# A change to a kernel

A Trainium2 kernel in raw Bass. Each change is traced through the code before it is run; then its result is given, and at the end why.

## The inputs

From the reference program:

~~~python
kernel_name = 'mk_xattn_ffn_d2_seqx_r8_e2f99d'
~~~

The reference program's inputs, by name, type and shape:

~~~text
x: float32 [4, 256, 256]
ctx_2048: float32 [4, 256, 256]
mask_BxS2_if1: int32 [4, 256]
L0_xattn_w_q: float32 [256, 256]
L0_xattn_w_k: float32 [64, 256]
L0_xattn_w_v: float32 [64, 256]
L0_xattn_w_o: float32 [256, 256]
L0_xattn_b_o: float32 [256]
L0_ffn_w1: float32 [704, 256]
L0_ffn_w2: float32 [704, 256]
L0_ffn_w3: float32 [256, 704]
L1_xattn_wq: float32 [256, 2048]
L1_xattn_wk: float32 [256, 512]
L1_xattn_wv: float32 [256, 512]
L1_xattn_wo: float32 [2048, 256]
L1_xattn_wk_ctx: float32 [256, 512]
L1_xattn_wv_ctx: float32 [256, 512]
L1_xattn_q_norm_w: float32 [128]
L1_xattn_k_norm_w: float32 [128]
L1_ffn_expert_wealth: float32 [8]
L1_ffn_conf_W: float32 [8, 256]
L1_ffn_conf_b: float32 [8]
L1_ffn_base_gate: float32 [256, 896]
L1_ffn_base_up: float32 [256, 896]
L1_ffn_base_down: float32 [896, 256]
L1_ffn_gate_A: float32 [8, 256, 64]
L1_ffn_gate_B: float32 [8, 64, 896]
L1_ffn_up_A: float32 [8, 256, 64]
L1_ffn_up_B: float32 [8, 64, 896]
L1_ffn_down_A: float32 [8, 896, 64]
L1_ffn_down_B: float32 [8, 64, 256]
~~~

## The kernel

This version passes the check below. Parts that the changes do not touch are left out, as marked.

~~~python
import numpy as np
import concourse.bass as bass
from concourse import mybir
from contextlib import ExitStack
F32 = mybir.dt.float32
BF16 = mybir.dt.bfloat16
I32 = mybir.dt.int32
ALU = mybir.AluOpType
ACT = mybir.ActivationFunctionType
AX = mybir.AxisListType
ds = bass.ds
P = 128
B, S, D = 4, 256, 256
NT = B * S // P
TB = S // P
# ... lines 16 to 32 left out
MT1 = HID1 // P
# ... lines 34 to 36 left out
class Chain:
    def __init__(self, eng, sem, i, per, start=0):
        self.eng, self.sem, self.i, self.per, self.start, self.k = eng, sem, i, per, start, 0
    def add(self, ins):
        ins.then_inc(self.sem, 1)
        self.k += 1
    def wait(self):
        self.eng.wait_ge(self.sem, self.i * self.per + self.start + self.k)
    def link(self, ins):
        self.add(ins)
        self.wait()
# ... lines 48 to 51 left out
    def done(self, n=None):
        assert self.k == (self.per if n is None else n), f"{self.sem}: the body adds {self.k}"
# ... lines 54 to 57 left out
class Program:
# ... lines 59 to 61 left out
    def sb(self, name, shape, dt=F32, ctx=None):
        return (ctx or self.top).enter_context(self.nc.sbuf_tensor(name, shape, dt))
# ... lines 64 to 68 left out
        if dt == BF16:
            v = v.bitcast(BF16)
        names = "abcd"[:len(shape)]
        return v.rearrange(f"p ({' '.join(names)}) -> p {' '.join(names)}", **dict(zip(names, shape)))
    def ps(self, name, shape, ctx, dt=F32):
# ... lines 74 to 93 stand in the diff
            chain.add(ins)
def split_weights(p, g, chunks, raw):
    def load(n):
        src, hi, lo, view = chunks[n - first]
        g.dma_start(view(raw[:, n % 2, :]), src).then_inc(p.weight_in[n % 2], 16)
        g.dma_start(hi, src).then_inc(p.weight_in[n % 2], 16)
    first, last = p.split, p.split + len(chunks)
    load(first)
    for n in range(first, last):
        src, hi, lo, view = chunks[n - first]
        if n + 1 < last:
# ... lines 105 to 108 left out
        g.tensor_tensor(lo, view(raw[:, n % 2, :]), hi, ALU.subtract).then_inc(p.weight_split, 1)
    g.wait_ge(p.weight_split, last)
    p.split = last
def setup(p):
    nc, a = p.nc, p.a
    p.X = p.sb("X", [P, NT, D])
    p.identf = p.sb("identf", [P, P])
# ... lines 116 to 124 stand in the diff
    p.split = 0
    p.room = p.sb("room", [P, ROOM // 4])
    p.used = 0
    p.CTS = p.carve([2, KD, B * S])
# ... lines 129 to 136 left out
def first_attention(p):
    nc, a = p.nc, p.a
    with ExitStack() as c:
        sb = lambda n, s, dt=F32: p.sb(n, s, dt, c)
# ... lines 141 to 143 left out
        Vaug = sb("Vaug", [P, NT, G0, 32])
# ... lines 145 to 151 left out
        with ExitStack() as c1:
            CT = p.sb("CT", [P, KD, B * S], F32, c1)
            wk = p.sb("wk0", [P, KD, G0 * HD0], F32, c1)
            wv = p.sb("wv0", [P, KD, G0 * HD0], F32, c1)
            mask_i = p.sb("mask_i", [P, NT], I32, c1)
            mask_r = p.sb("mask_r", [1, B * S], I32, c1)
            valid = p.sb("valid", [P, NT], F32, c1)
            pad_row = p.sb("pad_row", [1, B * S], BF16, c1)
# ... lines 160 to 168 stand in the diff
            (s_x, s_wq, s_wo, s_ct, s_wk, s_m, s_eng, s_v, s_k, s_khi, s_kr, s_kout, s_kin, s_rows, s_zero,
             s_valid, s_va, s_dch, s_cts, s_var, s_sd, s_rstd, s_xn, s_tr, s_xT, s_q, s_qhi, s_qr, s_qp, s_qout, s_qinA, s_qinB, s_qinC) = \
                p.sems(c1, "x0 wq0 wo0 ct0 wk0 m0 eng0 v0 k0 khi0 kr0 kout0 kin0 rows0 zero0 valid0 va0 dch0 cts0 "
                           "var0 sd0 rstd0 xn0 tr0 xT0 q0 qhi0 qr0 qp0 qout0 qinA0 qinB0 qinC0")
# ... lines 173 to 177 left out
            with nc.Block() as block:
                @block.sync
                def _(sp):
# ... lines 181 to 193 left out
                    with sp.Fori(0, B) as b:
                        sp.wait_ge(s_qp, b * 2 + 2)
                        sp.dma_start(q_scr[:, :, :, ds(b * S, S)].rearrange("a h p t -> p (a h) t"),
                                     qp[:, :, :, ds(b, 1), :].rearrange("p a h o t -> p (a h) (o t)")).then_inc(s_qout, 16)
# ... lines 198 to 202 left out
                def _(act):
                    act.dma_start(p.X[:, :, :], a["x"].rearrange("(t p) d -> p t d", p=P)).then_inc(s_x, 16)
# ... lines 205 to 208 left out
                    act.wait_ge(s_var, 1)
                    act.activation(rstd[:, 0, :], mv[:, :, 1], ACT.Sqrt, bias=p.eps[:, 0:1]).then_inc(s_sd, 1)
# ... lines 211 to 213 left out
                    def turned(b):
                        act.wait_ge(s_tr, b + 1)
                        act.activation(xT[:, :, :], bank[4][:, :].rearrange("p (k n) -> p k n", k=KD), ACT.Copy).then_inc(s_xT, 1)
                    def body(b, nxt):
                        act.wait_ge(s_q, b + 1)
                        act.activation(qp[:, 0, :, ds(b, 1), :].rearrange("p h o n -> p h (o n)"), bank[5][:, :].rearrange("p (h n) -> p h n", h=2),
                                       ACT.Copy, scale=HD0 ** -0.5).then_inc(s_qhi, 1)
                        if nxt is not None:
# ... lines 222 to 229 left out
                def _(g):
                    g.memset(p.eps[:, 0:1], 1e-5).then_inc(s_eng, 1)
                    g.memset(p.eps[:, 1:2], HD1 * 1e-6).then_inc(s_eng, 1)
                    g.memset(p.eps[:, 2:3], 1e-6).then_inc(s_eng, 1)
# ... lines 234 to 258 left out
                def _(v):
# ... lines 260 to 262 left out
                    for t in range(NT):
                        v.bn_stats(stats[:, t, :], p.X[:, t, :]).then_inc(s_dch, 1)
                    v.wait_ge(s_dch, NT)
                    for t in range(NT):
                        v.bn_aggr(mv[:, t, :], stats[:, t, :]).then_inc(s_var if t == NT - 1 else s_dch, 1)
                    v.memset(Vaug[:, :, :, :], 0.0).then_inc(s_dch, 1)
                    v.wait_ge(s_m, 32)
                    v.tensor_scalar(pad_row[:, :], mask_r[:, :], 0.0, NEG, ALU.is_equal, ALU.mult).then_inc(s_valid, 1)
                    v.tensor_scalar(valid[:, :], mask_i[:, :], 0.0, None, ALU.not_equal).then_inc(s_dch, 1)
                    v.wait_ge(s_sd, 1)
                    v.reciprocal(rstd[:, 1, :], rstd[:, 0, :]).then_inc(s_rstd, 1)
                    for n in range(2):
                        cols = slice(n * 512, (n + 1) * 512)
                        v.wait_ge(s_khi, n + 1)
                        v.tensor_tensor(kr[:, n, :], bank[2 + n][0:64, :], kp[:, 0, cols], ALU.subtract).then_inc(s_kr, 1)
# ... lines 278 to 280 left out
                        v.tensor_tensor(kp[:, 2, cols], kr[:, n, :], kp[:, 1, cols], ALU.subtract).then_inc(s_kr, 1)
                    v.wait_ge(s_dch, 2 * NT + 1)
                    v.wait_ge(s_v, 1)
                    v.tensor_tensor(Vaug[:, :, :, 0:8], bank[0][:, :].rearrange("p (t g d) -> p t g d", t=NT, g=G0),
                                    valid[:, :].rearrange("p (t a b) -> p t a b", a=1, b=1).broadcast_to([P, NT, G0, 8]),
                                    ALU.mult).then_inc(s_va, 1)
                    v.tensor_copy(Vaug[:, :, :, 8:9], valid[:, :].rearrange("p (t a b) -> p t a b", a=1, b=1).broadcast_to([P, NT, G0, 1])).then_inc(s_va, 1)
                    v.wait_ge(s_rstd, 1)
                    def normed(b):
                        for t in range(TB):
                            one = lambda r: r[:, ds(2 * b + t, 1), :].rearrange("p o n -> p (o n)")
                            v.tensor_scalar(p.xn[:, t, :], one(p.X), mv[:, ds(2 * b + t, 1), 0:1].rearrange("p a o -> p (a o)"),
                                            rstd[:, 1, ds(2 * b + t, 1)], ALU.subtract, ALU.mult).then_inc(s_xn, 1)
                    def body(b, nxt):
                        if nxt is not None:
                            v.wait_ge(s_tr, b + 1)
# ... lines 297 to 300 left out
                        v.scalar_tensor_tensor(qr[:, :, :], psq, HD0 ** -0.5, part(0), ALU.mult, ALU.subtract).then_inc(s_qr, 1)
# ... lines 302 to 304 left out
                        v.tensor_tensor(part(2), qr[:, :, :], part(1), ALU.subtract).then_inc(s_qp, 1)
# ... lines 306 to 311 left out
                    v.tensor_tensor(p.CTS[:, 1, :, :], CT[:, :, :], p.CTS[:, 0, :, :], ALU.subtract).then_inc(s_cts, 1)
                @block.tensor
                def _(pe):
# ... lines 315 to 328 left out
                    def turn(b):
                        pe.wait_ge(s_xn, b * TB + TB)
# ... lines 331 to 333 left out
                        mm.then_inc(s_tr, 1)
# ... lines 335 to 346 left out
        with ExitStack() as c2:
# ... lines 348 to 358 left out
            with nc.Block() as block:
# ... lines 360 to 409 left out
                def _(v):
                    def maxima(b, n):
                        h, j = n // HALF, n % HALF
                        for i in range(3):
                            v.wait_ge(s_a, b * 3 * NG + 3 * n + i + 1)
                            if i == 0:
                                v.tensor_reduce(NM[:, :, 0, h, j, :].rearrange("p e q -> p q e"),
                                                bank[3][:, :].rearrange("p (q e n) -> p q e n", q=2, e=2), AX.X, ALU.max, negate=True).then_inc(s_fa, 1)
                            else:
                                v.tensor_reduce(NM[:, :, 1, h, j, i - 1], bank[3 + i][:, :].rearrange("p (e n) -> p e n", e=2),
                                                AX.X, ALU.max, negate=True).then_inc(s_fa, 1)
                    def normalise(b, h, ch):
                        v.wait_ge(s_t, b * 2 + h + 1)
                        for qb in range(TB):
                            T = bank[6 + qb][:, :].rearrange("p (m d) -> p m d", d=32)
                            ch.link(v.reciprocal(rinv[:, qb, :], T[:, :, 8]))
                            v.tensor_tensor(AO[:, qb, h * P:(h + 1) * P].rearrange("p (m d) -> p m d", d=8), T[:, :, 0:8],
                                            rinv[:, qb, :].rearrange("p (m o) -> p m o", o=1).broadcast_to([P, 16, 8]), ALU.mult).then_inc(s_ao, 1)
                    def body(b, nxt):
                        ch = Chain(v, s_dch, b, 4)
                        v.tensor_copy(VS[:, :, :, :, :].rearrange("p h k j d -> p k h (j d)"),
                                      Vaug[:, ds(2 * b, 2), :, :].rearrange("p k (h j) d -> p k h (j d)", h=2)).then_inc(s_vs, 1)
# ... lines 432 to 438 left out
                        v.tensor_tensor(x, bank[7][:, :].rearrange("p (t d) -> p t d", t=TB), x, ALU.add).then_inc(s_xr, 1)
# ... lines 440 to 445 left out
                def _(pe):
                    def maxima(b, n):
# ... lines 448 to 458 left out
                        for pp in range(2):
# ... lines 460 to 464 left out
                            q = Qst[:, h, 2 * j + pp, ds(b, 1), P:S].rearrange("p o n -> p (o n)")
                            pe.matmul(o[:, :], q, Kst[:, :, h, j, ds(b, 1), :].rearrange("p e o n -> p (e o) n"), start=True, stop=False)
# ... lines 467 to 472 left out
                    def scores(b, n):
                        h, j = n // HALF, n % HALF
                        qs = Qst[:, h, 2 * j:2 * j + 2, ds(b, 1), :].rearrange("p j o n -> p (j o) n")
                        for e in range(2):
                            if n >= 1:
                                pe.wait_ge(s_e, b * 3 * NG + 3 * n - 2 + e)
                            pe.matmul(bank[e][:, :], Kst[:, e, h, j, ds(b, 1), 0:P].rearrange("p o n -> p (o n)"), qs, start=True, stop=False)
# ... lines 480 to 484 left out
                        for e in range(2):
                            mm = pe.matmul(bank[2][:, e * S:(e + 1) * S], Kst[:, e, h, j, ds(b, 1), P:S].rearrange("p o n -> p (o n)"),
# ... lines 487 to 522 left out
                    def body(b, nxt):
                        pe.wait_ge(s_ndma, b * 64 + 64)
                        fill = iter(range(NG))
                        def between():
                            if nxt is not None:
# ... lines 528 to 539 left out
                        if nxt is not None:
                            turn_maxima(nxt)
                        output(b)
                    for n in range(NG):
                        maxima(0, n)
# ... lines 545 to 551 stand in the diff
        sb = lambda n, s, dt=F32: p.sb(n, s, dt, c)
        W12 = sb("W12", [P, KD, 2 * HID0], BF16)
        W3 = sb("W3", [P, HT0, D], BF16)
        mean = sb("mean", [P, 3])
        inv = sb("inv", [P, 3])
        w12, w3 = p.w12, p.w3
        with ExitStack() as c1:
            asum = p.sb("asum", [P, 3], F32, c1)
            ones = p.sb("ones", [P, P], F32, c1)
            tot = p.ps("tot", [P, 512], c1)
            (s_d, s_sum, s_tot, s_mean) = p.sems(c1, "d4 sum4 tot4 mean4")
            def ternary(eng, raw, out, m, link):
                link(eng.tensor_scalar(raw, raw, inv[:, m:m + 1], 1.0, ALU.mult, ALU.min))
                link(eng.tensor_scalar(raw, raw, -1.0, MAGIC, ALU.max, ALU.add))
                return eng.tensor_scalar(out, raw, MAGIC, None, ALU.subtract)
            with nc.Block() as block:
                @block.vector
                def _(v):
                    ch = Chain(v, s_d, 0, 0)
                    ch.add(v.memset(ones[:, :], 1.0))
                    for m in range(2):
                        ch.add(v.tensor_reduce(asum[:, m:m + 1], w12[:, :, m * HID0:(m + 1) * HID0], AX.XY, ALU.add, apply_absolute_value=True))
                    ch.add(v.tensor_reduce(asum[:, 2:3], w3[:, :, :], AX.XY, ALU.add, apply_absolute_value=True))
# ... lines 575 to 577 left out
                    ch.link(v.tensor_scalar(mean[:, :], tot[:, 0:3], 1.0 / (D * HID0), 1e-5, ALU.mult, ALU.max))
                    v.reciprocal(inv[:, :], mean[:, :]).then_inc(s_mean, 1)
                    v.wait_ge(s_mean, 1)
                    for m in range(2):
                        cols = slice(m * HID0, (m + 1) * HID0)
                        ch.add(ternary(v, w12[:, :, cols], W12[:, :, cols], m, ch.link))
# ... lines 584 to 591 left out
        hq = sb("hq", [P, TB, D], BF16)
# ... lines 593 to 600 left out
        (s_var, s_sd, s_xn, s_dch, s_hq, s_tr, s_hqT, s_a, s_sa, s_sil, s_h2, s_ht, s_h2T, s_y, s_x, s_tern) = \
            p.sems(c, "var5 sd5 xn5 dch5 hq5 tr5 hqT5 a5 sa5 sil5 h25 ht5 h2T5 y5 x5 tern5")
        with nc.Block() as block:
            @block.gpsimd
            def _(g):
                ch = Chain(g, s_tern, 0, 0)
# ... lines 607 to 621 stand in the diff
                        act.activation(sil[:, t, :], G[t][:, 0:HID0], ACT.Silu, scale=sa[:, 2 * t:2 * t + 1]).then_inc(s_sil, 1)
                    if nxt is not None:
                        turned(nxt)
                    for t in range(TB):
                        act.wait_ge(s_ht, b * TB + t + 1)
# ... lines 627 to 640 stand in the diff
                    ch.link(v.tensor_scalar(am[:, :], am[:, :], 1e-5, None, ALU.max))
                    ch.link(v.reciprocal(qs[:, 0:TB], am[:, :]))
                    ch.link(v.tensor_scalar(qs[:, 0:TB], qs[:, 0:TB], 127.0, None, ALU.mult))
                    ch.link(v.tensor_scalar(qs[:, TB:2 * TB], am[:, :], 1.0 / 127.0, None, ALU.mult))
                    for t in range(TB):
                        ch.add(v.tensor_scalar(q[:, t, :], p.xn[:, t, :], qs[:, t:t + 1], -128.0, ALU.mult, ALU.max))
                    ch.wait()
                    ch.link(v.tensor_scalar(q[:, :, :], q[:, :, :], 127.0, MAGIC, ALU.min, ALU.add))
                    v.tensor_scalar(hq[:, :, :], q[:, :, :], MAGIC, None, ALU.subtract).then_inc(s_hq, 1)
                def scales(b, ch):
                    ch.add(v.tensor_scalar(sa[:, 0:2 * TB:2], qs[:, TB:2 * TB], mean[:, 0:1], None, ALU.mult))
                    v.tensor_scalar(sa[:, 1:2 * TB:2], qs[:, TB:2 * TB], mean[:, 1:2], None, ALU.mult).then_inc(s_sa, 1)
                    v.wait_ge(s_sa, b + 1)
                def body(b, nxt):
                    ch = Chain(v, s_dch, b, LINKS_B, LINKS_B0)
                    scales(b, ch)
                    if nxt is not None:
                        front(nxt, ch)
                    for t in range(TB):
                        v.wait_ge(s_sil, b * TB + t + 1)
                        ch.add(v.scalar_tensor_tensor(h[:, t, :], U[t][:, 0:HID0], sa[:, 2 * t + 1:2 * t + 2], sil[:, t, :], ALU.mult, ALU.mult))
                    ch.wait()
                    ch.link(v.tensor_reduce(hm[:, 0, :], h[:, :, :], AX.X, ALU.max, apply_absolute_value=True))
                    ch.link(v.tensor_scalar(hm[:, 0, :], hm[:, 0, :], 1e-5, None, ALU.max))
                    ch.link(v.reciprocal(hm[:, 1, :], hm[:, 0, :]))
                    ch.add(v.tensor_scalar(hm[:, 2, :], hm[:, 1, :], 127.0, None, ALU.mult))
                    ch.link(v.tensor_scalar(hm[:, 3, :], hm[:, 0, :], 1.0 / 127.0, mean[:, 2:3], ALU.mult, ALU.mult))
                    for t in range(TB):
                        ch.add(v.tensor_scalar(h[:, t, :], h[:, t, :], hm[:, 2, t:t + 1], -128.0, ALU.mult, ALU.max))
                    ch.wait()
                    ch.link(v.tensor_scalar(h[:, :, :], h[:, :, :], 127.0, MAGIC, ALU.min, ALU.add))
                    for t in range(TB):
                        v.tensor_scalar(h2[:, t, :], h[:, t, :], MAGIC, None, ALU.subtract).then_inc(s_h2, 1)
                    for t in range(TB):
                        v.wait_ge(s_y, b * TB + t + 1)
                        v.scalar_tensor_tensor(xt(b, t), U[t][:, 0:D], hm[:, 3, t:t + 1], xt(b, t), ALU.mult, ALU.add).then_inc(s_x, 1)
                    if nxt is not None:
# ... lines 678 to 683 stand in the diff
            @block.tensor
            def _(pe):
                def turn(b):
                    pe.wait_ge(s_hq, b + 1)
# ... lines 688 to 691 left out
                    mm.then_inc(s_tr, 1)
                def body(b, nxt):
# ... lines 694 to 703 left out
                    if nxt is not None:
# ... lines 705 to 707 left out
                    for t in range(TB):
# ... lines 709 to 714 left out
                        pe.wait_ge(s_h2T, b * TB + t + 1)
                        for k in range(HT0):
                            n = min(P, HID0 - k * P)
                            mm = pe.matmul(U[t][:, 0:D], h2T[0:n, t, k, :], W3[0:n, k, :], start=(k == 0), stop=(k == HT0 - 1))
# ... lines 719 to 726 stand in the diff
    CHUNKS = ("k", "kc", "v", "vc", "q0", "q1", "q2", "q3")
    with ExitStack() as c:
        sb = lambda n, s, dt=F32: p.sb(n, s, dt, c)
        CQ = sb("CQ", [P, TB, HD1])
# ... lines 731 to 735 left out
        R = sb("R", [P, 3, CH])
# ... lines 737 to 744 left out
        bias = sb("bias", [P, 2, 4])
        sm = sb("sm", [P, 2, 4])
        rs = sb("rs", [P, 2, 4])
# ... lines 748 to 754 left out
        with ExitStack() as c1:
            rope = p.sb("rope", [P, TB, 4, 64], F32, c1)
            qkw = p.sb("qkw", [1, 2 * HD1], F32, c1)
            (s_w, s_wr, s_r, s_t, s_m) = p.sems(c1, "w6 wr6 r6 t6 m6")
            with nc.Block() as block:
# ... lines 760 to 770 left out
                def _(v):
# ... lines 772 to 774 left out
                    for w, C_, S_ in ((0, CQ, SQ), (1, CK, SK)):
                        for t in range(TB):
                            v.tensor_tensor(C_[:, t, :], rope[:, t, 0:2, :].rearrange("p a n -> p (a n)"), WR[:, w, :], ALU.mult).then_inc(s_t, 1)
                            v.tensor_tensor(S_[:, t, 0:64], rope[:, t, 2, :], WR[:, w, 64:128], ALU.mult).then_inc(s_t, 1)
                            v.tensor_tensor(S_[:, t, 64:128], rope[:, t, 3, :], WR[:, w, 0:64], ALU.mult).then_inc(s_t, 1)
# ... lines 780 to 783 left out
        NU = KV1 * TB
        KTS = [2 + 1 + u % TB for u in range(NU)]
        EV = sum(KTS)
        FIRST = [sum(KTS[:u]) for u in range(NU)]
        (s_var, s_sd, s_xn, s_dch, s_tr, s_hhi, s_hlo, s_pj, s_sq, s_vhi, s_vev, s_pf, s_rt, s_ro, s_ri, s_rT, s_rhi, s_rlo,
# ... lines 789 to 803 left out
        with nc.Block() as block:
            @block.gpsimd
            def _(g):
# ... lines 807 to 811 left out
                for w in range(2):
                    for t in range(ET1):
                        r0 = (w * ET1 + t) * P
                        chunks.append((a["gu_B"][r0:r0 + P, :], p.WB[:, 0, w, t, :], p.WB[:, 1, w, t, :], lambda r: r[:, 0:HID1]))
# ... lines 816 to 824 stand in the diff
                def project(b):
                    def hi_of(n):
                        t, ch = rsteps[n]
                        act.wait_ge(s_rT, b * NR + n + 1)
                        act.activation(place(t, ch, 0), bank[5 + n % 2][:, :].rearrange("p (h n) -> p h n", h=4), ACT.Copy).then_inc(s_rhi, 1)
                    r = 0
                    for n, (t, ch) in enumerate(steps):
# ... lines 832 to 837 left out
                        for h in range(4):
                            ins = act.activation(junk[:, h, :], bk[:, h * HD1:(h + 1) * HD1], ACT.Square, accum_out=ssq[:, t, h0 + h:h0 + h + 1])
                        ins.then_inc(s_sq, 1)
                        act.wait_ge(s_sq, b * NR + r + 1)
                        if ch[0] == "k":
                            act.activation(rms[:, t, h0:h0 + 4], ssq[:, t, h0:h0 + 4], ACT.Sqrt, bias=p.eps[:, 2:3], scale=1.0 / HD1).then_inc(s_rt, 1)
                        else:
                            act.activation(rms[:, t, h0:h0 + 4], ssq[:, t, h0:h0 + 4], ACT.Sqrt, bias=p.eps[:, 1:2]).then_inc(s_rt, 1)
# ... lines 846 to 850 left out
                def attend(b, nxt):
                    def exps(u, s):
# ... lines 853 to 855 left out
                        act.wait_ge(s_nb, b * 2 * NU + w + 1)
                        for i in range(2):
                            h = 2 * s + i
                            ins = act.activation(Pr[:, u % 2, h, 0:nk], bank[2 * s + i][:, 0:nk], ACT.Exp, bias=bias[:, u % 2, h:h + 1],
                                                 scale=rk[:, t, 2 * KV1 + REP1 * g + h:2 * KV1 + REP1 * g + h + 1], accum_out=sm[:, u % 2, h:h + 1])
                        ins.then_inc(s_e, 1)
# ... lines 862 to 869 left out
                    for u in range(NU):
                        evac(u, 0)
                        evac(u, 1)
                        if u + 1 < NU:
                            exps(u + 1, 0)
                        if u == NU - 1 and nxt is not None:
                            turned(nxt)
                        evac(u, 2)
                        if u + 1 < NU:
                            exps(u + 1, 1)
                        evac(u, 3)
                        g, t = u // TB, u % TB
# ... lines 882 to 903 stand in the diff
                def add_result(b):
                    v.wait_ge(s_y, b + 1)
                    x = p.X[:, ds(2 * b, TB), :]
                    v.tensor_tensor(x, bank[7][:, :].rearrange("p (t d) -> p t d", t=TB), x, ALU.add).then_inc(s_x, 1)
                def project(b, prev, ch_):
                    def lo_of(n):
                        t, ch = rsteps[n]
                        v.wait_ge(s_rhi, b * NR + n + 1)
                        v.tensor_tensor(place(t, ch, 1), bank[5 + n % 2][:, :].rearrange("p (h n) -> p h n", h=4), place(t, ch, 0), ALU.subtract).then_inc(s_rlo, 1)
                    r = nv = 0
                    for n, (t, ch) in enumerate(steps):
                        if ch[0] == "v":
# ... lines 916 to 918 left out
                            v.tensor_tensor(V[:, 1, row, :], bank[1 + n % 4][:, :], V[:, 0, row, :], ALU.subtract).then_inc(s_vev, 1)
# ... lines 920 to 927 left out
                        if ch == "kc":
                            ch_.add(v.tensor_tensor(Rf, bf, full(WR[:, 1, :]), ALU.mult))
                        else:
                            C_, S_ = (CK, SK) if ch == "k" else (CQ, SQ)
                            ch_.add(v.tensor_tensor(Rf, bf, full(C_[:, t, :]), ALU.mult))
                            ch_.add(v.tensor_tensor(R2h[:, :, 0, :], bk[:, :, 1, :], full(S_[:, t, 0:64]), ALU.mult))
                            ch_.add(v.tensor_tensor(R2h[:, :, 1, :], bk[:, :, 0, :], full(S_[:, t, 64:128]), ALU.mult))
                        v.wait_ge(s_rt, b * NR + r + 1)
                        ins = v.reciprocal(rk[:, t, h0:h0 + 4], rms[:, t, h0:h0 + 4])
                        ins.then_inc(s_pf, 1)
                        ch_.wait()
                        if ch == "k":
                            ch_.link(v.tensor_tensor(R[:, r % 3, :], R[:, r % 3, :], R2[:, :], ALU.add))
                        if ch[0] == "k":
                            v.wait_ge(s_pf, b * NR + r + 1)
                            v.tensor_tensor(Rf, Rf, rk[:, t, h0:h0 + 4].rearrange("p (h o) -> p h o", o=1).broadcast_to([P, 4, HD1]), ALU.mult).then_inc(s_ro, 1)
                        else:
                            v.tensor_tensor(R[:, r % 3, :], R[:, r % 3, :], R2[:, :], ALU.add).then_inc(s_ro, 1)
# ... lines 946 to 951 left out
                    if prev is not None:
                        add_result(prev)
                def attend(b, nxt, ch_):
                    def maxima(u, s):
# ... lines 956 to 958 left out
                        v.wait_ge(s_s, b * 2 * NU + w + 1)
                        for i in range(2):
                            ch_.add(v.tensor_reduce(nm[:, u % 2, 2 * s + i:2 * s + i + 1], bank[2 * s + i][:, 0:nk], AX.X, ALU.max, negate=True))
                        ch_.wait()
                        h = 2 * KV1 + REP1 * g + 2 * s
                        v.tensor_tensor(bias[:, u % 2, 2 * s:2 * s + 2], nm[:, u % 2, 2 * s:2 * s + 2], rk[:, t, h:h + 2], ALU.mult).then_inc(s_nb, 1)
                    def norms(u, s):
                        nk = KTS[u] * P
                        v.wait_ge(s_e, b * 2 * NU + 2 * u + s + 3)
                        ch_.link(v.reciprocal(rs[:, u % 2, 2 * s:2 * s + 2], sm[:, u % 2, 2 * s:2 * s + 2]))
                        for h in (2 * s, 2 * s + 1):
                            v.tensor_scalar(Pr[:, u % 2, h, 0:nk], Pr[:, u % 2, h, 0:nk], rs[:, u % 2, h:h + 1], None, ALU.mult).then_inc(s_p, 1)
                    def evac(u, k):
                        i = FIRST[u] + k
                        if k < KTS[u]:
                            v.wait_ge(s_evA, b * EV + i + 1)
                            v.tensor_tensor(PTs[:, 1, i % 4, :], bank[4 + i % 2][:, :], PTs[:, 0, i % 4, :], ALU.subtract).then_inc(s_evD, 1)
# ... lines 976 to 979 left out
                    for u in range(NU):
                        g, t = u // TB, u % TB
                        if u + 1 < NU:
                            maxima(u + 1, 0)
                        evac(u, 0)
                        if u + 1 < NU:
                            maxima(u + 1, 1)
                        evac(u, 1)
                        if u + 1 < NU:
                            norms(u + 1, 0)
                        if u == NU - 1 and nxt is not None:
# ... lines 991 to 993 left out
                        if u + 1 < NU:
                            norms(u + 1, 1)
                        v.wait_ge(s_ohi, b * NU + u + 1)
                        hd = slice(REP1 * g, REP1 * g + REP1)
# ... lines 998 to 1004 stand in the diff
                    if nxt is not None:
                        project(nxt, b, ch_)
                        ch_.done()
                    else:
                        add_result(b)
# ... lines 1010 to 1016 stand in the diff
                rounds(v, body)
            @block.tensor
            def _(pe):
                def turned(b):
                    pe.wait_ge(s_xn, b + 1)
                    for k in range(KD):
                        for t in range(TB):
                            mm = pe.transpose(bank[0][:, k * S + t * P:k * S + (t + 1) * P], p.xn[:, t, k * P:(k + 1) * P], p.identf[:, :])
                    mm.then_inc(s_tr, 1)
# ... lines 1026 to 1034 left out
                def project(b, prev):
# ... lines 1036 to 1044 left out
                    for n, (t, ch) in enumerate(steps):
# ... lines 1046 to 1050 left out
                        if ch[-1] == "c":
                            act_ = lambda part, k: p.CTS[:, part, k, ds(b * S + t * P, P)]
# ... lines 1053 to 1062 left out
                        if prev is not None:
                            if n == 0:
                                pe.wait_ge(s_olo, prev * NU + NU)
# ... lines 1066 to 1077 left out
                def attend(b, nxt):
                    pe.wait_ge(s_rlo, b * NR + NR)
                    pe.wait_ge(s_vev, b * 2 * TB + 2 * TB)
                    def scores(u, s):
                        g, t = u // TB, u % TB
                        nk = KTS[u] * P
                        pe.wait_ge(s_e, b * 2 * NU + 2 * u + s + 1)
# ... lines 1085 to 1091 left out
                    def spread(u, k):
                        i = FIRST[u] + k
                        pe.wait_ge(s_evD, b * EV + i + 1)
                        for h in range(REP1):
                            if k == 0 and h % 2 == 0:
                                pe.wait_ge(s_p, b * 4 * NU + 4 * u + h + 2)
                            mm = pe.transpose(bank[4 + i % 2][:, h * P:(h + 1) * P], Pr[:, u % 2, h, k * P:(k + 1) * P], p.identf[:, :])
                        mm.then_inc(s_kT, 1)
                    def product(u, k):
                        i = FIRST[u] + k
                        if k == 0 and u >= 2:
                            pe.wait_ge(s_olo, b * NU + u - 1)
# ... lines 1104 to 1126 left out
                def body(b, nxt):
# ... lines 1128 to 1130 left out
                    else:
                        pe.wait_ge(s_olo, b * NU + NU)
# ... lines 1133 to 1140 left out
def second_ffn(p):
    nc, a = p.nc, p.a
    with ExitStack() as c:
        sb = lambda n, s, dt=F32: p.sb(n, s, dt, c)
# ... lines 1145 to 1176 left out
        HW = sb("HW", [P, 2, MT1, 2 * S], BF16)
        HS = sb("HS", [P, 2, MT1, S], BF16)
# ... lines 1179 to 1212 left out
        (s_var, s_sd, s_xn, s_dch, s_tr, s_hf, s_hhi, s_hlo, s_lg, s_conf, s_diff, s_ex, s_rt, s_rtT, s_rtc, s_zp, s_zhi, s_zlo,
# ... lines 1214 to 1219 left out
        with nc.Block() as block:
            @block.gpsimd
            def _(g):
# ... lines 1223 to 1226 left out
                chunks.append((rows(a["base_d"], 0, MT1), WD[:, 0], WD[:, 1], some(MT1, D)))
# ... lines 1228 to 1232 left out
            def _(sp):
                with sp.Fori(0, B) as b:
                    sp.wait_ge(s_x, b * TB + TB + 1)
                    sp.dma_start(a["out"].rearrange("(t p) d -> p t d", p=P)[:, ds(b * TB, TB), :], p.X[:, ds(b * TB, TB), :]).then_inc(s_out, 16)
# ... lines 1237 to 1245 stand in the diff
                    act.activation(hf[:, :, :], hp, ACT.Copy).then_inc(s_hf, 1)
                    act.activation(hT[:, 0, :, :], hp, ACT.Copy).then_inc(s_hhi, 1)
                    act.wait_ge(s_lg, b + 1)
                    act.activation(conf[:, :, :], bank[7][:, 0:TB * E1].rearrange("p (t e) -> p t e", t=TB), ACT.Sigmoid).then_inc(s_conf, 1)
# ... lines 1250 to 1254 left out
                def body(b, nxt):
# ... lines 1256 to 1264 left out
                    def base_out(m):
                        act.wait_ge(s_bs, b * MT1 + m + 1)
                        if m >= 2:
                            act.wait_ge(s_ul, b * MT1 + m - 1)
                        act.activation(BS[:, m % 2, :, :], bank[6 + m % 2][:, :].rearrange("p (w n) -> p w n", w=2), ACT.Copy).then_inc(s_bev, 1)
                    def high(m):
                        act.wait_ge(s_hw, b * MT1 + m + 1)
                        act.activation(HW[:, 0, m, :], hw[:, m % 2, :, :].rearrange("p s n -> p (s n)"), ACT.Copy).then_inc(s_hwhi, 1)
                        act.wait_ge(s_hs, b * MT1 + m + 1)
                        act.activation(HS[:, 0, m, :], hs[:, m % 2, :], ACT.Copy).then_inc(s_hshi, 1)
                    base_out(0)
                    for m in range(MT1):
                        if m + 1 < MT1:
                            base_out(m + 1)
                        act.wait_ge(s_gl, b * MT1 + m + 1)
# ... lines 1280 to 1301 stand in the diff
                    v.wait_ge(s_conf, b + 1)
                    row = lambda r: r.rearrange("p (o e) -> p o e", o=1).broadcast_to([P, TB, E1])
                    col = lambda r: r.rearrange("p (t o) -> p t o", o=1).broadcast_to([P, TB, E1])
                    ch.link(v.tensor_tensor(conf[:, :, :], conf[:, :, :], row(worth[:, :]), ALU.mult))
                    for s in range(2):
                        mask = RT[:, :, s * E1:(s + 1) * E1]
                        ch.link(v.tensor_reduce(best[:, s, :], conf[:, :, :], AX.X, ALU.max))
                        ch.link(v.tensor_tensor(eq[:, :, :], conf[:, :, :], col(best[:, s, :]), ALU.is_equal))
                        ch.link(v.tensor_tensor(eq[:, :, :], eq[:, :, :], row(order[:, :]), ALU.mult))
                        ch.link(v.tensor_reduce(best[:, 3, :], eq[:, :, :], AX.X, ALU.min))
                        ch.link(v.tensor_tensor(mask, row(order[:, :]), col(best[:, 3, :]), ALU.is_equal))
                        if s == 0:
                            ch.link(v.scalar_tensor_tensor(conf[:, :, :], mask, -1e38, conf[:, :, :], ALU.mult, ALU.add))
                    v.tensor_tensor(best[:, 2, :], best[:, 1, :], best[:, 0, :], ALU.subtract).then_inc(s_diff, 1)
                    v.wait_ge(s_ex, b + 1)
                    ch.link(v.tensor_scalar(best[:, 3, :], best[:, 2, :], 1.0, None, ALU.add))
                    ch.link(v.reciprocal(RT[:, :, 16], best[:, 3, :]))
                    v.tensor_tensor(RT[:, :, 17], RT[:, :, 16], best[:, 2, :], ALU.mult).then_inc(s_rt, 1)
                def body(b, nxt):
                    ch = Chain(v, s_dch, b, LINKS_D, LINKS_D0)
                    xt = lambda t: p.X[:, ds(2 * b + t, 1), :].rearrange("p o n -> p (o n)")
                    v.wait_ge(s_mk, b * ET1 + ET1)
                    for w in range(2):
                        for i in (2 * w, 2 * w + 1):
                            v.wait_ge(s_zhi, b * 4 + i + 1)
                            tt = slice(2 * (i % 2), 2 * (i % 2) + 2)
                            v.tensor_tensor(z[:, 1, w, tt, :], bank[2 + i][:, :].rearrange("p (t n) -> p t n", t=2), z[:, 0, w, tt, :],
                                            ALU.subtract).then_inc(s_zlo, 1)
                        v.wait_ge(s_zlo, b * 4 + 2 * w + 2)
                        for x in range(2):
                            v.tensor_tensor(zm[:, x, w, :, :].rearrange("p t (s n) -> p t s n", s=2),
                                            z[:, x, w, :, :].rearrange("p t (o n) -> p t o n", o=1).broadcast_to([P, ET1, 2, S]),
                                            MK[:, :, :, :], ALU.mult).then_inc(s_zm, 1)
                    v.wait_ge(s_wrep, b + 1)
                    def adds(m):
                        v.wait_ge(s_bev, b * MT1 + m + 1)
                        for w, dst, s_done in ((0, gl, s_gl), (1, ul, s_ul)):
                            v.wait_ge(s_lo, b * 2 * MT1 + 2 * m + w + 1)
                            v.tensor_tensor(dst[:, m % 2, :].rearrange("p (s n) -> p s n", s=2),
                                            bank[2 + 2 * (m % 2) + w][:, :].rearrange("p (s n) -> p s n", s=2),
                                            BS[:, m % 2, w:w + 1, :].broadcast_to([P, 2, S]), ALU.add).then_inc(s_done, 1)
                    def finish(m):
                        v.wait_ge(s_sil, b * MT1 + m + 1)
                        v.wait_ge(s_ul, b * MT1 + m + 1)
                        hm = hw[:, m % 2, :, :]
                        ch.link(v.tensor_tensor(hm.rearrange("p s n -> p (s n)"), sil[:, m % 2, :], ul[:, m % 2, :], ALU.mult))
                        v.tensor_tensor(hm, hm, wrep[:, :, :], ALU.mult).then_inc(s_hw, 1)
                        v.wait_ge(s_hw, b * MT1 + m + 1)
                        v.tensor_tensor(hs[:, m % 2, :], hm[:, 0, :], hm[:, 1, :], ALU.add).then_inc(s_hs, 1)
                        v.wait_ge(s_hwhi, b * MT1 + m + 1)
                        v.tensor_tensor(HW[:, 1, m, :], hm.rearrange("p s n -> p (s n)"), HW[:, 0, m, :], ALU.subtract).then_inc(s_hwlo, 1)
                        v.wait_ge(s_hshi, b * MT1 + m + 1)
                        v.tensor_tensor(HS[:, 1, m, :], hs[:, m % 2, :], HS[:, 0, m, :], ALU.subtract).then_inc(s_hslo, 1)
                        v.wait_ge(s_hslo, b * MT1 + m + 1)
                    for m in range(MT1):
                        adds(m)
# ... lines 1358 to 1364 stand in the diff
                    for t in range(ET1):
                        v.wait_ge(s_yp, b * ET1 + t + 1)
                        ch.link(v.tensor_tensor(yt[:, t, :, :], bank[2 + t][:, :].rearrange("p (s n) -> p s n", s=2), MK[:, t, :, :], ALU.mult))
                        v.tensor_tensor(ys[:, t, :], yt[:, t, 0, :], yt[:, t, 1, :], ALU.add).then_inc(s_ys, 1)
                        v.wait_ge(s_yhi, b * ET1 + t + 1)
                        v.tensor_tensor(YS[:, 1, t, :], ys[:, t, :], YS[:, 0, t, :], ALU.subtract).then_inc(s_ylo, 1)
                    for t in range(TB):
                        v.wait_ge(s_y, b * TB + t + 1)
                        v.tensor_tensor(xt(t), bank[t][:, 0:D], xt(t), ALU.add).then_inc(s_x, 1)
                    if nxt is not None:
# ... lines 1375 to 1381 stand in the diff
            @block.tensor
            def _(pe):
                def turn(b):
                    pe.wait_ge(s_xn, b + 1)
                    for k in range(KD):
                        for t in range(TB):
                            mm = pe.transpose(bank[6][:, k * S + t * P:k * S + (t + 1) * P], p.xn[:, t, k * P:(k + 1) * P], p.identf[:, :])
                    mm.then_inc(s_tr, 1)
# ... lines 1390 to 1413 left out
                def base(b, m):
                    if m >= 2:
                        pe.wait_ge(s_bev, b * MT1 + m - 1)
# ... lines 1417 to 1421 left out
                def experts(b, m):
                    for w in range(2):
                        if m >= 2:
                            pe.wait_ge((s_gl, s_ul)[w], b * MT1 + m - 1)
# ... lines 1426 to 1431 left out
                def body(b, nxt):
# ... lines 1433 to 1446 left out
                    for m in range(MT1):
                        experts(b, m)
                        if m + 2 < MT1:
                            base(b, m + 2)
                    if nxt is not None:
                        pe.wait_ge(s_bev, b * MT1 + MT1)
# ... lines 1453 to 1455 left out
                    for m in range(MT1):
                        pe.wait_ge(s_hslo, b * MT1 + m + 1)
# ... lines 1458 to 1460 left out
                    if nxt is not None:
# ... lines 1462 to 1542 left out
~~~

## The check

Each version is built for the chip and then run in the instruction-level simulator with its race detector on. The run must end, and the outputs must be finite and agree with the reference within bounds. A version can fail by a data race, a semaphore race, a deadlock, NaN or inf, wrong values, a read of memory that it has not written, or a refusal by the build. The simulator fills memory that was never written with NaN and refuses most reads of bytes that still belong to an earlier tile.

## Change 1, to the kernel above

~~~diff
--- before.py
+++ after.py
@@ -74,20 +74,26 @@
         return ctx.enter_context(self.nc.psum_tensor(name, shape, dt))
     def sems(self, ctx, names):
         return [ctx.enter_context(self.nc.semaphore(n)) for n in names.split()]
-def layernorm(v, x, stats, mv, xn, rs, ln_var, ln_sd, chain, ready, it):
-    for t in range(TB):
-        chain.add(v.bn_stats(stats[:, t, :], x(t)))
+def norm_stats(p, v, chain, ln_var, ln_sd):
+    for t in range(NT):
+        chain.add(v.bn_stats(p.ln_stats[:, t, :], p.X[:, t, :]))
     chain.pause()
-    for t in range(TB):
-        last = v.bn_aggr(mv[:, t, :], stats[:, t, :])
-        if t == TB - 1:
+    for t in range(NT):
+        last = v.bn_aggr(p.ln_mv[:, t, :], p.ln_stats[:, t, :])
+        if t == NT - 1:
             last.then_inc(ln_var, 1)
         else:
             chain.add(last)
-    v.wait_ge(ln_sd, it + 1)
-    chain.link(v.reciprocal(rs[:, TB:2 * TB], rs[:, 0:TB]))
+    v.wait_ge(ln_sd, 1)
+    chain.link(v.reciprocal(p.ln_rs[:, 1, :], p.ln_rs[:, 0, :]))
+def norm_roots(p, act, ln_var, ln_sd):
+    act.wait_ge(ln_var, 1)
+    act.activation(p.ln_rs[:, 0, :], p.ln_mv[:, :, 1], ACT.Sqrt, bias=p.eps[:, 0:1]).then_inc(ln_sd, 1)
+def normalise(p, v, b, chain, ready):
     for t in range(TB):
-        ins = v.tensor_scalar(xn[:, t, :], x(t), mv[:, t, 0:1], rs[:, TB + t:TB + t + 1], ALU.subtract, ALU.mult)
+        tile = ds(TB * b + t, 1)
+        flat = lambda r: r.rearrange("p o n -> p (o n)")
+        ins = v.tensor_scalar(p.xn[:, t, :], flat(p.X[:, tile, :]), flat(p.ln_mv[:, tile, 0:1]), p.ln_rs[:, 1, tile], ALU.subtract, ALU.mult)
         if t == TB - 1:
             ins.then_inc(ready, 1)
         else:
@@ -116,9 +122,9 @@
     p.identb = p.sb("identb", [P, P], BF16)
     p.eps = p.sb("eps", [P, 3])
     p.ones1 = p.sb("ones1", [1, P])
-    p.ln_stats = p.sb("ln_stats", [P, TB, 6])
-    p.ln_mv = p.sb("ln_mv", [P, TB, 2])
-    p.ln_rs = p.sb("ln_rs", [P, 2 * TB])
+    p.ln_stats = p.sb("ln_stats", [P, NT, 6])
+    p.ln_mv = p.sb("ln_mv", [P, NT, 2])
+    p.ln_rs = p.sb("ln_rs", [P, 2, NT])
     p.xn = p.sb("xn", [P, TB, D])
     p.weight_in = p.sems(p.top, "weight_in0 weight_in1")
     (p.weight_split,) = p.sems(p.top, "weight_split")
@@ -160,9 +166,7 @@
             one_row = p.sb("one_row", [1, B * S], BF16, c1)
             kp = p.sb("kp", [G0 * HD0, NPART, B * S], BF16, c1)
             kr = p.sb("kr", [G0 * HD0, 2, 512], F32, c1)
-            stats = p.sb("stats0", [P, NT, 6], F32, c1)
-            mv = p.sb("mv0", [P, NT, 2], F32, c1)
-            rstd = p.sb("rstd0", [P, 2, NT], F32, c1)
+            stats, mv, rstd = p.ln_stats, p.ln_mv, p.ln_rs
             xT = p.sb("xT", [P, KD, S], F32, c1)
             qp = p.sb("qp", [P, NPART, 2, B, S], BF16, c1)
             qr = p.sb("qr", [P, 2, S], F32, c1)
@@ -545,7 +549,7 @@
                     turn_maxima(0)
                     pe.sem_inc(s_pv, 1)
                     rounds(pe, body)
-LINKS_B0, LINKS_B = 14, 25
+LINKS_B0, LINKS_B = 26, 20
 def first_ffn(p):
     nc, a = p.nc, p.a
     with ExitStack() as c:
@@ -607,15 +611,10 @@
                 ch.link(ternary(g, w3, W3[:, :, :], 2, ch.link))
             @block.scalar
             def _(act):
-                def front(b):
-                    act.wait_ge(s_var, b + 1)
-                    act.activation(p.ln_rs[:, 0:TB], p.ln_mv[:, :, 1], ACT.Sqrt, bias=p.eps[:, 0:1]).then_inc(s_sd, 1)
                 def turned(b):
                     act.wait_ge(s_tr, b + 1)
                     act.activation(hqT[:, :, :], G[1][:, 0:256].bitcast(BF16).rearrange("p (k n) -> p k n", k=KD), ACT.Copy).then_inc(s_hqT, 1)
                 def body(b, nxt):
-                    if nxt is not None:
-                        front(nxt)
                     act.wait_ge(s_sa, b + 1)
                     for t in range(TB):
                         act.wait_ge(s_a, b * TB + t + 1)
@@ -627,14 +626,14 @@
                         src = G[t][:, 0:HT0 * 64].bitcast(BF16).rearrange("p (k n) -> p k n", n=P)
                         act.activation(h2T[:, t, 0:HT0 - 1, :], src[:, 0:HT0 - 1, :], ACT.Copy)
                         act.activation(h2T[0:64, t, HT0 - 1, :], src[0:64, HT0 - 1, :], ACT.Copy).then_inc(s_h2T, 1)
-                front(0)
+                norm_roots(p, act, s_var, s_sd)
                 turned(0)
                 rounds(act, body)
             @block.vector
             def _(v):
                 xt = lambda b, t: p.X[:, ds(2 * b + t, 1), :].rearrange("p o n -> p (o n)")
                 def front(b, ch):
-                    layernorm(v, lambda t: xt(b, t), p.ln_stats, p.ln_mv, p.xn, p.ln_rs, s_var, s_sd, ch, s_xn, b)
+                    normalise(p, v, b, ch, s_xn)
                     v.wait_ge(s_xn, b + 1)
                     ch.wait()
                     ch.link(v.tensor_reduce(am[:, :], p.xn[:, :, :], AX.X, ALU.max, apply_absolute_value=True))
@@ -678,6 +677,7 @@
                         ch.done()
                 v.sem_inc(s_x, 1)
                 first = Chain(v, s_dch, 0, LINKS_B0)
+                norm_stats(p, v, first, s_var, s_sd)
                 front(0, first)
                 first.done()
                 rounds(v, body)
@@ -719,8 +719,8 @@
                         mm.then_inc(s_y, 1)
                 turn(0)
                 rounds(pe, body)
-LINKS_C0, LINKS_C = 40, 88
-LINKS_D0, LINKS_D = 20, 31
+LINKS_C0, LINKS_C = 52, 83
+LINKS_D0, LINKS_D = 32, 26
 def second_attention(p):
     nc, a = p.nc, p.a
     NH = H1 + 2 * KV1
@@ -816,9 +816,6 @@
                 split_weights(p, g, chunks, raw)
             @block.scalar
             def _(act):
-                def normed(b):
-                    act.wait_ge(s_var, b + 1)
-                    act.activation(p.ln_rs[:, 0:TB], p.ln_mv[:, :, 1], ACT.Sqrt, bias=p.eps[:, 0:1]).then_inc(s_sd, 1)
                 def turned(b):
                     act.wait_ge(s_tr, b + 1)
                     act.activation(hT[:, 0, :, :], bank[0][:, :].rearrange("p (k n) -> p k n", k=KD), ACT.Copy).then_inc(s_hhi, 1)
@@ -882,22 +879,17 @@
                         act.wait_ge(s_pvk, b * EV + FIRST[u] + KTS[u] + 4)
                         act.activation(OT[:, 0, REP1 * g:REP1 * g + REP1, t * P:(t + 1) * P],
                                        bank[6 + u % 2][:, :].rearrange("p (h n) -> p h n", h=4), ACT.Copy).then_inc(s_ohi, 1)
-                        if u == NU - 2 and nxt is not None:
-                            normed(nxt)
                 def body(b, nxt):
                     attend(b, nxt)
                     if nxt is not None:
                         project(nxt)
                 act.sem_inc(s_e, 2)
-                normed(0)
+                norm_roots(p, act, s_var, s_sd)
                 turned(0)
                 project(0)
                 rounds(act, body)
             @block.vector
             def _(v):
-                xt = lambda b, t: p.X[:, ds(2 * b + t, 1), :].rearrange("p o n -> p (o n)")
-                def normed(b, ch_):
-                    layernorm(v, lambda t: xt(b, t), p.ln_stats, p.ln_mv, p.xn, p.ln_rs, s_var, s_sd, ch_, s_xn, b)
                 def turned(b):
                     v.wait_ge(s_hhi, b + 1)
                     v.tensor_tensor(hT[:, 1, :, :], bank[0][:, :].rearrange("p (k n) -> p k n", k=KD), hT[:, 0, :, :], ALU.subtract).then_inc(s_hlo, 1)
@@ -998,7 +990,7 @@
                         v.tensor_tensor(OT[:, 1, hd, t * P:(t + 1) * P], bank[6 + u % 2][:, :].rearrange("p (h n) -> p h n", h=4),
                                         OT[:, 0, hd, t * P:(t + 1) * P], ALU.subtract).then_inc(s_olo, 1)
                         if u == NU - 2 and nxt is not None:
-                            normed(nxt, ch_)
+                            normalise(p, v, nxt, ch_, s_xn)
                 def body(b, nxt):
                     ch_ = Chain(v, s_dch, b, LINKS_C, LINKS_C0)
                     attend(b, nxt, ch_)
@@ -1010,7 +1002,8 @@
                 v.sem_inc(s_evD, 2)
                 v.sem_inc(s_x, 1)
                 first = Chain(v, s_dch, 0, LINKS_C0)
-                normed(0, first)
+                norm_stats(p, v, first, s_var, s_sd)
+                normalise(p, v, 0, first, s_xn)
                 turned(0)
                 project(0, None, first)
                 first.done()
@@ -1237,9 +1230,6 @@
                 sp.wait_ge(s_out, 16 * B)
             @block.scalar
             def _(act):
-                def normed(b):
-                    act.wait_ge(s_var, b + 1)
-                    act.activation(p.ln_rs[:, 0:TB], p.ln_mv[:, :, 1], ACT.Sqrt, bias=p.eps[:, 0:1]).then_inc(s_sd, 1)
                 def route(b):
                     act.wait_ge(s_tr, b + 1)
                     hp = bank[6][:, :].rearrange("p (k n) -> p k n", k=KD)
@@ -1280,22 +1270,17 @@
                         act.activation(sil[:, m % 2, :], gl[:, m % 2, :], ACT.Silu).then_inc(s_sil, 1)
                         if m >= 1:
                             high(m - 1)
-                        if m == MT1 - 2 and nxt is not None:
-                            normed(nxt)
                     high(MT1 - 1)
                     if nxt is not None:
                         route(nxt)
                     for t in range(ET1):
                         act.wait_ge(s_ys, b * ET1 + t + 1)
                         act.activation(YS[:, 0, t, :], ys[:, t, :], ACT.Copy).then_inc(s_yhi, 1)
-                normed(0)
+                norm_roots(p, act, s_var, s_sd)
                 route(0)
                 rounds(act, body)
             @block.vector
             def _(v):
-                def normed(b, ch):
-                    xt = lambda t: p.X[:, ds(2 * b + t, 1), :].rearrange("p o n -> p (o n)")
-                    layernorm(v, xt, p.ln_stats, p.ln_mv, p.xn, p.ln_rs, s_var, s_sd, ch, s_xn, b)
                 def route(b, ch):
                     v.wait_ge(s_hhi, b + 1)
                     v.tensor_tensor(hT[:, 1, :, :], bank[6][:, :].rearrange("p (k n) -> p k n", k=KD), hT[:, 0, :, :], ALU.subtract).then_inc(s_hlo, 1)
@@ -1358,7 +1343,7 @@
                         if m >= 1:
                             finish(m - 1)
                         if m == MT1 - 2 and nxt is not None:
-                            normed(nxt, ch)
+                            normalise(p, v, nxt, ch, s_xn)
                     finish(MT1 - 1)
                     if nxt is not None:
                         route(nxt, ch)
@@ -1375,7 +1360,8 @@
                         ch.done()
                 v.sem_inc(s_x, 1)
                 first = Chain(v, s_dch, 0, LINKS_D0)
-                normed(0, first)
+                norm_stats(p, v, first, s_var, s_sd)
+                normalise(p, v, 0, first, s_xn)
                 route(0, first)
                 first.done()
                 rounds(v, body)
~~~

### Trace

1. Hunks in order.
   - `layernorm` becomes `norm_stats` (all NT tiles, once), `norm_roots` (one ACT Sqrt) and `normalise` (one round's two tiles into `p.xn`).
   - `p.ln_stats`, `p.ln_mv`, `p.ln_rs` grow to [P,8,6], [P,8,2], [P,2,8].
   - `first_attention` aliases its `stats, mv, rstd` to them.
   - LINKS_B0/B go from 14/25 to 26/20, C0/C from 40/88 to 52/83, D0/D from 20/31 to 32/26.
   - `first_ffn`: ACT loses `front(b)` (wait `s_var` b+1, increment `s_sd`) and calls `norm_roots` once; the vector `front` calls `normalise`, and `norm_stats` runs in the prologue.
   - `second_attention` and `second_ffn`: ACT `normed` is removed, vector `normed` becomes `normalise`, and the prologue gains `norm_stats`.

2. Shapes and space. NT = 4·256/128 = 8 and TB = 2. Growth per partition is 144 + 48 + 48 = 240 bytes, while three scoped tensors of 320 bytes in all leave `c1`; no total can be formed from the printed lines. `flat(p.ln_mv[:, tile, 0:1])` is [P,1,1] made [P,1]; `p.ln_rs[:, 1, tile]` is [P,1]. `first_attention` already feeds the same forms to `tensor_scalar`. Operands are SBUF fp32, legal for VectorE and ScalarE.

3. Chain counts for `first_ffn`. The body of `pause` is left out, so call its addition x. Old `layernorm`: 2 + x + 1 + 1 + 1 = 5+x. The rest of `front` adds five links, two adds and one link: 8. Old LINKS_B0 = 13+x = 14, so x = 1. The new prologue is 8 + 1 + 7 + 1 for `norm_stats`, 1 for `normalise`, 8 for the rest: 26, as written. The body adds 1 (`scales`), 1+8 (`front`), then 2 + 5 + 2 + 1: 20, as written. For C and D the changes are +12 and −5, the same differences. The counts agree.

4. Are statistics taken once still the right ones? Round b writes only tiles 2b and 2b+1: `xt(b, t)` in `first_ffn`, `ds(2 * b, TB)` in `add_result`, `xt(t)` in `second_ffn`. Round nxt's tiles are untouched in that phase until their own round, so values at phase start equal the old ones. The last writers of X in the preceding phase are VectorE instructions in an earlier Block.

5. New semaphore use. `s_var` reaches 1 on the last `bn_aggr`; `norm_roots` waits for 1 and raises `s_sd` to 1; VectorE waits for 1, then links the reciprocal. The seven earlier aggregates raise only the chain semaphore, but the VectorE queue is FIFO, and `first_attention` reads eight tiles on the same signal. Later `normalise` calls only read `ln_mv` and `ln_rs`, whose last writers were waited for through `s_sd` and the reciprocal's link. Nothing rewrites them within a phase.

6. What else did the removed wait `v.wait_ge(ln_sd, it + 1)` order? In `first_ffn`, old ACT ran `front(0)`, `turned(0)`, then `body(0)` starting with `front(1)`. `turned(0)` has `act.wait_ge(s_tr, b + 1)`, raised by PE's `turn(0)`. So `s_sd` = 2 came after PE had finished the transposes of round 0, and VectorE's `front(1)` waited for that. This was a PE → ACT → VectorE edge, and it is gone.

7. Which buffer needed that edge? `hq` is `sb("hq", [P, TB, D], BF16)`, one copy without a round index. VectorE writes all of it in `v.tensor_scalar(hq[:, :, :], q[:, :, :], MAGIC, ...).then_inc(s_hq, 1)`. PE's `turn` opens with `pe.wait_ge(s_hq, b + 1)` and ends with `mm.then_inc(s_tr, 1)`; its transpose lines are left out, but the wait and the destination `hqT` identify `hq` as the operand.

8. First trip on VectorE by hand. Prologue: `norm_stats`, `front(0)` writes `hq`, `s_hq` = 1. Then `body(0)`: `scales(0)` does two small ops and waits `s_sa` ≥ 1, VectorE's own increment. `front(1)` follows: `normalise`, a wait on `s_xn` ≥ 2 (its own), chain waits on `s_dch` (its own), then the second write of `hq`. Could a wait on `s_tr`, `s_hqT` or `s_a` sit between? `front`, `scales` and the start of `body` are printed whole and hold none; the first wait on another engine, `v.wait_ge(s_sil, b * TB + t + 1)`, comes after `front(nxt)`.

9. So PE's round-0 transposes of `hq` and VectorE's round-1 write of `hq` share only the edge `s_hq` ≥ 1, which orders the first write before the read. The Trainium skill states that engines are independent processors with their own streams, synchronised only through semaphores, so the read is not ordered before the second write. About a dozen VectorE ops make the overlap unlikely in time, but that is no order. `rounds` is left out, but it is called per engine with that engine's body; no printed line gives it a wait on PE.

10. A middle and the last trip. For nxt = 2, VectorE in `body(0)` later waits `s_sil` and `s_y` of round 0 before `body(1)`. PE's place for `turn(1)` lies in lines left out (705 to 707, before the `h2T` products), so `s_y` of round 0 may cover it. In the last body nxt is None and `front` is skipped. The first trip is enough.

11. The same question for `p.xn` in `second_attention`. PE's `turned(b)` reads `p.xn` and raises `s_tr`; ACT waits it and raises `s_hhi`; VectorE's `turned(b)` has `v.wait_ge(s_hhi, b + 1)` before `attend(b)` reaches `normalise(nxt)`. That line keeps the order.

12. In `second_ffn`, VectorE's `route(b)` likewise waits `s_hhi` b+1 before `body(b)` calls `normalise(nxt)`, and ACT raises it after `s_tr`. In `first_ffn`, `p.xn` itself is read only by VectorE in the printed lines.

13. Weighing. Constants, shapes and reused statistics hold. The one fault found is the lost order on single-buffered `hq` in the first round of `first_ffn`: finite values are likely, but the race detector should see a PE read and a VectorE write that nothing orders. The forecast is a data race there; the residual doubt is the unseen body of `rounds` and the transpose lines.

Verdict before the run: it fails with a data race (chance of passing: 10 in 100).

### Result

The version failed with a data race.

~~~text
RaceCondition: Single-core race (core 0)
WRITE(hq) without proper synchronization with prior op READ(hq) which is PE instruction #738, but this WRITE is only synchronized with PE instructions through #737.
Prior Instruction I-2253 :  PE Matmult wait:S[hq5]>=1 out=[dt.bfloat16@G1_set:[[2048, 128], [1, 128]]] in=[dt.bfloat16@identb_set:[[128, 128], [1, 128]], dt.bfloat16@hq_set:[[512, 128], [1, 128]]] start_tensor_calc=True stop_tensor_calc=True is_transpose=True tile_size=(128, 128) tile_position=(0, 0) 
Current Instruction I-2162 : DVE TensorScalarPtr wait:S[dch5]>=R[DVE_tmp_2159] out=[dt.bfloat16@hq_set:[[512, 128], [1, 512]]] in=[dt.float32@q_set:[[512, 128], [1, 512]], 12582912] op0=AluOpType.subtract reverse0=False op1=AluOpType.bypass reverse1=False apply_transpose=False is_tensor_scalar_addr=False is_scalar_tensor_tensor=False is_tensor_tensor_scan=False negate_second_output=False  update:S[hq5]++1
~~~

## Trying a fix

Step 9 found this race. Matmult I-2253, PE #738 with `S[hq5]>=1`, is the transpose reading `hq`; the DVE write I-2162 waits only on `dch5` and is ordered through PE #737. VectorE must wait for `s_tr`, the transposes' completion, before each later `front`.

~~~diff
--- before.py
+++ after.py
@@ -655,4 +655,5 @@
                     scales(b, ch)
                     if nxt is not None:
+                        v.wait_ge(s_tr, b + 1)
                         front(nxt, ch)
                     for t in range(TB):
~~~

With `s_tr` at `b + 1`, the transposes of round b have read `hq` before `front(nxt, ch)` overwrites it. `turn(b)` needs only a round already written by VectorE, so no cycle appears. The wait adds nothing to the chain, so 26 and 20 stand. PE alone raises `s_tr`, in order, which avoids a semaphore race. The other phases keep their `s_hhi` waits; left-out lines could still hide a second lost order. Chance of passing: 90 in 100.

The patched version passed the check.

The pass confirms that the `s_tr` wait orders the `hq` rewrite, and all of change 1 stays; it was not run on a chip. The patch cures the fault. "before each later `front`" is too strict: only the `hq` write needs the order, and the wait placed there also holds back `normalise`, which does not touch `hq`. Later rounds do not need it: the printed waits on `s_tr` in ACT's `turned(nxt)`, on `s_h2T` in PE and on `s_y` in VectorE already carry the order. The forecast's "no cycle appears" leaned on left-out lines.

## Why change 1 failed

The deciding rule, from the Trainium skill's architecture page, is that engines order each other only through semaphores. In the kernel before change 1, ACT passed `act.wait_ge(s_tr, b + 1)` in `turned(0)` before `front(1)` raised `s_sd` to 2, so `layernorm`'s `v.wait_ge(ln_sd, it + 1)` also carried PE's finish. A chip could overwrite `hq` under a pending transpose; that was not run.

The trace in hindsight. The forecast was right. Steps 6 to 9 decided it. One side remark is false: step 7 calls `hqT` the transposes' destination, but the message shows the transpose writing `G1_set`, and ACT's `turned` then copies `G[1]` into `hqT`; the forecast does not rest on it. The sums recount: 26 and 20 links, differences of +12 and −5, 240 bytes of growth against 320.

Step 3 inferred one addition in the unprinted `pause`. Step 7 inferred the transposes' operand; the message confirms `hq_set`. Step 9 rested on the unseen `rounds`, and step 10 left PE's `turn(1)` open. Step 11 is printed for round 0 only; for later rounds the place of `turned(nxt)` is left out. The message settles step 9. The patched version's pass, with only the `s_tr` wait added, settles steps 3 and 11 and the hand-over in step 5 for the checker; it does not test step 10, because the patch waits in every round that has a next one.

To carry over. When work is hoisted out of a round loop and its cross-engine wait goes with it, list what the signalling engine had itself waited for, and check that every access which that wait had ordered is still ordered, directly or through another engine. Here that was the rewrite of a buffer after its earlier reads.
